# A change to a kernel

A Trainium2 kernel in Tile. Each change is traced through the code before it is run; then its result is given, and at the end why.

## The inputs

The reference program's inputs, by name, type and shape:

~~~text
L0_attn_x: float32 [16, 256, 128]
L0_attn_wq: float32 [128, 128]
L0_attn_bq: float32 [128]
L0_attn_wk: float32 [128, 128]
L0_attn_bk: float32 [128]
L0_attn_wv: float32 [128, 128]
L0_attn_bv: float32 [128]
L0_attn_wo: float32 [128, 128]
L0_attn_bo: float32 [128]
L0_attn_wi1: float32 [64, 128]
L0_attn_bi1: float32 [64]
L0_attn_wi2: float32 [1, 64]
L0_attn_bi2: float32 [1]
L0_ffn_wg: float32 [128, 8]
L0_ffn_w1: float32 [8, 128, 256]
L0_ffn_w3: float32 [8, 128, 256]
L0_ffn_w2: float32 [8, 256, 128]
L1_attn_w_qkv: float32 [128, 3072]
L1_attn_w_out: float32 [1024, 128]
L1_ffn_gate_w: float32 [8, 128]
L1_ffn_w_up: float32 [8, 256, 128]
L1_ffn_w_down: float32 [8, 128, 256]
L1_ffn_expert_bias: float32 [8]
L2_attn_Wq: float32 [128, 128]
L2_attn_Wk: float32 [128, 128]
L2_attn_Wv: float32 [128, 128]
L2_attn_Wqkv: float32 [384, 128]
L2_attn_bqkv: float32 [384]
L2_attn_Wop: float32 [32, 128]
L2_attn_W2: float32 [1, 32]
L2_attn_b2: float32 [1]
L2_ffn_w1_w: float32 [512, 128]
L2_ffn_w1_s: float32 [512]
L2_ffn_w2_w: float32 [512, 128]
L2_ffn_w2_s: float32 [512]
L2_ffn_h1_w: float32 [512, 512]
L2_ffn_h1_s: float32 [512]
L2_ffn_h2_w: float32 [512, 512]
L2_ffn_h2_s: float32 [512]
L2_ffn_w3_w: float32 [128, 512]
L2_ffn_w3_s: float32 [128]
L3_attn_Wq: float32 [128, 1024]
L3_attn_Wk: float32 [128, 1024]
L3_attn_Wv: float32 [128, 1024]
L3_attn_Wo: float32 [1024, 128]
L3_attn_bo: float32 [128]
L3_ffn_kernel: float32 [128, 128]
L3_ffn_bias: float32 [128]
L3_ffn_a: float32 [128, 16]
L3_ffn_b: float32 [16, 128]
~~~

## The kernel

This version passes the check below. Parts that the changes do not touch are left out, as marked.

~~~python
import math
from contextlib import ExitStack
import concourse.bass as bass
import concourse.tile as tile
from concourse import bass_isa, mybir
from concourse.masks import make_identity
from concourse._compat import with_exitstack
F32 = mybir.dt.float32
I32 = mybir.dt.int32
AF = mybir.ActivationFunctionType
ALU = mybir.AluOpType
AX = mybir.AxisListType
PSUM = bass.MemoryType.PSUM
DRAM = bass.MemoryType.DRAM
P = 128
D = 128
T = 4096
CT = 512
NC = T // CT
TT = CT // P
S = 256
EPS = 1e-5
BIG = 1e30
def bcast(ap, axis, n):
    ap = ap.unsqueeze(axis)
    shape = list(ap.shape)
    shape[axis] = n
    return ap.to_broadcast(shape)
class Ctx:
    def __init__(self, ctx, tc):
        self.tc, self.nc = tc, tc.nc
        self.const = ctx.enter_context(tc.tile_pool(name="const", bufs=1))
        self.xp = ctx.enter_context(tc.tile_pool(name="xp", bufs=10))
        self.ps = ctx.enter_context(tc.tile_pool(name="ps", bufs=2, space=PSUM))
        self.n_evac = 0
    def sc(self):
        return self.ps.tile([P, 2, 512], F32, tag="sc", name="sc")
    def tp(self):
        return self.ps.tile([P, 512], F32, tag="tp", name="tp")
    def mm(self):
        return self.ps.tile([P, 512], F32, tag="mm", name="mm")
    def evac(self, out, in_, scale=None, share=(0, 1)):
        on = share[self.n_evac % len(share)]
        self.n_evac += 1
        if on:
            self.nc.scalar.activation(out, in_, AF.Copy, scale=1.0 if scale is None else scale)
        elif scale is None:
            self.nc.vector.tensor_copy(out, in_)
        else:
            self.nc.vector.tensor_scalar(out, in_, scale, None, ALU.mult)
    def load(self, pool, name, shape, src):
        t = pool.tile(shape, F32, name=name)
        self.nc.sync.dma_start(t, src)
        return t
    def column(self, pool, name, vec, n=P):
        k = vec.shape[0] // n
        t = pool.tile([n, k], F32, name=name)
        with self.nc.allow_non_contiguous_dma(reason="a bias vector"):
            self.nc.sync.dma_start(t, vec.rearrange("(k p) -> p k", p=n))
        return t
    def row(self, pool, name, vec):
        t = pool.tile([P, vec.shape[0]], F32, name=name)
        self.nc.sync.dma_start(t, vec.partition_broadcast(P))
        return t
    def layernorm(self, pool, x, xn):
        nc = self.nc
        st = pool.tile([P, TT, 6], F32, tag="ln_st", name="ln_st")
        mv = pool.tile([P, TT, 2], F32, tag="ln_mv", name="ln_mv")
        for t in range(TT):
            nc.vector.bn_stats(st[:, t, :], x[:, t, :])
            nc.vector.bn_aggr(mv[:, t, :], st[:, t, :])
        v = pool.tile([P, TT], F32, tag="ln_v", name="ln_v")
        nc.vector.tensor_scalar(v, mv[:, :, 1], EPS, None, ALU.add)
        yi = pool.tile([P, TT], I32, tag="ln_y", name="ln_y")
        nc.vector.tensor_scalar(yi, v.bitcast(I32), -0.5, float(0x5F3759DF), ALU.mult, ALU.add)
        y = yi.bitcast(F32)
        h = pool.tile([P, TT], F32, tag="ln_h", name="ln_h")
        for _ in range(4):
            nc.vector.scalar_tensor_tensor(h, y, -0.5, y, ALU.mult, ALU.mult)
            nc.vector.tensor_tensor(h, h, v, ALU.mult)
            nc.vector.scalar_tensor_tensor(y, h, 1.5, y, ALU.add, ALU.mult)
        for t in range(TT):
            nc.vector.tensor_scalar(
                xn[:, t, :], x[:, t, :], mv[:, t, 0:1], y[:, t : t + 1], ALU.subtract, ALU.mult
            )
    def transpose4(self, dst, src):
        pt = self.tp()
        for t in range(4):
            self.nc.tensor.transpose(pt[:, t * P : (t + 1) * P], src[:, t, :], self.ident)
        self.evac(dst, pt)
    def sigmoid(self, pool, out, in_, neg_bias=0.0):
        nc = self.nc
        e = pool.tile(list(out.shape), F32, tag="sig_e", name="sig_e")
        nc.scalar.activation(e, in_, AF.Exp, scale=-1.0, bias=neg_bias)
        nc.vector.tensor_scalar(e, e, 1.0, None, ALU.add)
        nc.vector.reciprocal(out, e)
def make_consts(k):
    nc, const = k.nc, k.const
    def full(name, shape, val):
        t = const.tile(shape, F32, name=name)
        nc.gpsimd.memset(t, val)
        return t
    def keep(t, pattern, base, mult, op, fill):
        nc.gpsimd.affine_select(
            out=t, in_=t, pattern=pattern, compare_op=op, fill=fill, base=base, channel_multiplier=mult
        )
    k.ident = const.tile([P, P], F32, name="ident")
    make_identity(nc, k.ident)
    k.causal = full("causal", [P, 384], 0.0)
    keep(k.causal[:, 0:128], [[-1, 128]], 0, 1, ALU.is_ge, 1e9)
    keep(k.causal[:, 128:384], [[-1, 256]], 128, 1, ALU.is_ge, 1e9)
    k.sparse = full("sparse", [P, 384], 0.0)
    keep(k.sparse[:, 0:128], [[-1, 128]], 0, 1, ALU.is_ge, BIG)
    keep(k.sparse[:, 128:384], [[-1, 256]], 128, 1, ALU.is_ge, BIG)
    keep(k.sparse[:, 64:128], [[1, 64]], 64 + 16, -1, ALU.is_ge, BIG)
    keep(k.sparse[:, 192:384], [[1, 192]], 64 + 16 - 128, -1, ALU.is_ge, BIG)
    k.dist = const.tile([P, 384], F32, name="dist")
    nc.gpsimd.iota(k.dist[:, 0:256], [[1, 256]], base=0, channel_multiplier=-1, allow_small_or_imprecise_dtypes=True)
    keep(k.dist[:, 0:256], [[1, 256]], 0, -1, ALU.is_ge, 1e18)
    nc.gpsimd.tensor_copy(k.dist[:, 256:384], k.dist[:, 0:128])
    k.before8 = full("before8", [P, 8, 8], 1.0)
    keep(k.before8, [[1, 8], [-1, 8]], 0, 0, ALU.is_gt, 0.0)
KEEP = 76
NH0 = 16
NE = 8
CAP = 512
HID = 256
def layer0(k, a, x_out, load_next):
    tc, nc = k.tc, k.nc
    with ExitStack() as ctx:
        w = ctx.enter_context(tc.tile_pool(name="w0", bufs=1))
        keepp = ctx.enter_context(tc.tile_pool(name="keep0", bufs=NC))
        one = ctx.enter_context(tc.tile_pool(name="one0", bufs=1))
        p2 = ctx.enter_context(tc.tile_pool(name="p0", bufs=2))
        dram = ctx.enter_context(tc.tile_pool(name="dram0", bufs=1, space=DRAM))
        xn_d = dram.tile([T, D], F32, name="xn_d")
        acc_d = dram.tile([T, D], F32, name="acc_d")
        x_in = a["L0_attn_x"].rearrange("b s d -> (b s) d")
        def full(name, shape, val):
            t = w.tile(shape, F32, name=name)
            nc.gpsimd.memset(t, val)
            return t
        ones = full("ones", [P, P], 1.0)
        ustrict = full("ustrict", [P, P], 1.0)
        nc.gpsimd.affine_select(
            out=ustrict, in_=ustrict, pattern=[[1, P]], compare_op=ALU.is_gt, fill=0.0, base=0, channel_multiplier=-1
        )
        iota = w.tile([P, P], F32, name="iota")
        nc.gpsimd.iota(iota, [[1, P]], base=0, channel_multiplier=0, allow_small_or_imprecise_dtypes=True)
        tokid = w.tile([P, 32], F32, name="tokid")
        nc.gpsimd.iota(tokid, [[P, 32]], base=0, channel_multiplier=1, allow_small_or_imprecise_dtypes=True)
        before = full("before", [P, 2, S], 1.0)
        nc.gpsimd.affine_select(
            out=before, in_=before, pattern=[[P, 2], [-1, S]], compare_op=ALU.is_gt, fill=0.0, base=0,
            channel_multiplier=1,
        )
        hm = full("hm", [P, NH0], 1.0)
        nc.gpsimd.affine_select(
            out=hm, in_=hm, pattern=[[-8, NH0]], compare_op=ALU.is_ge, fill=0.0, base=0, channel_multiplier=1
        )
        nc.gpsimd.affine_select(
            out=hm, in_=hm, pattern=[[8, NH0]], compare_op=ALU.is_ge, fill=0.0, base=7, channel_multiplier=-1
        )
        xns, xnTs = [], []
        for c in range(NC):
            x = k.xp.tile([P, TT, D], F32, tag="x", name="x")
            nc.sync.dma_start(x, x_in[c * CT : (c + 1) * CT, :].rearrange("(t p) d -> p t d", p=P))
            if c == 0:
                wg = k.load(w, "wg", [P, NE], a["L0_ffn_wg"])
            xn = keepp.tile([P, TT, D], F32, tag="xn", name="xn")
            k.layernorm(p2, x, xn)
            nc.sync.dma_start(xn_d[c * CT : (c + 1) * CT, :].rearrange("(t p) d -> p t d", p=P), xn)
            xnT = keepp.tile([P, CT], F32, tag="xnT", name="xnT")
            k.transpose4(xnT, xn)
            xns.append(xn)
            xnTs.append(xnT)
        nc.sync.dma_start(acc_d, x_in)
        wq = k.load(w, "wq", [P, D], a["L0_attn_wqT"])
        wk = k.load(w, "wk", [P, D], a["L0_attn_wkT"])
        wv = k.load(w, "wv", [P, D], a["L0_attn_wvT"])
        wo = k.load(w, "wo", [P, D], a["L0_attn_woT"])
        wi1 = k.load(w, "wi1", [P, 64], a["L0_attn_wi1T"])
        wi2 = k.load(w, "wi2", [64, 1], a["L0_attn_wi2T"])
        wi2r = w.tile([64, P], F32, name="wi2r")
# ... lines 185 to 190 left out
        bo = k.row(w, "bo", a["L0_attn_bo"])
        w1 = k.load(w, "w1", [P, NE, HID], a["L0_ffn_w1"].rearrange("e d h -> d e h"))
        w3 = k.load(w, "w3", [P, NE, HID], a["L0_ffn_w3"].rearrange("e d h -> d e h"))
        w2 = k.load(w, "w2", [P, NE, 2, D], a["L0_ffn_w2"].rearrange("e (c p) d -> p e c d", p=P))
        load_next()
        sc = one.tile([P, NE, 32], F32, name="gate")
        for c in range(NC):
# ... lines 198 to 203 left out
            m = p2.tile([P, TT], F32, tag="g_m", name="g_m")
            nc.vector.tensor_reduce(m, lg, AX.X, ALU.max)
            e = p2.tile([P, TT, NE], F32, tag="g_e", name="g_e")
# ... lines 207 to 213 left out
        thr = one.tile([P, NE], I32, name="thr")
        nc.vector.memset(thr, 0)
        thr_f = thr.bitcast(F32)
        cnt = one.tile([P, NE], F32, name="cnt")
        for bit in range(29, -1, -1):
            cand = p2.tile([P, NE], I32, tag="cand", name="cand")
            nc.vector.tensor_single_scalar(cand, thr, 1 << bit, op=ALU.bitwise_or)
            ge = p2.tile([P, NE, 32], F32, tag="ge", name="ge")
# ... lines 222 to 225 left out
            inc = p2.tile([P, NE], I32, tag="inc", name="inc")
            nc.vector.tensor_scalar(inc, pc[:, :NE], float(CAP), float(1 << bit), ALU.is_ge, ALU.mult)
            nc.vector.tensor_tensor(thr, thr, inc, ALU.bitwise_or)
        def flat(t):
            return t.rearrange("p e t -> p (e t)")
        def prefix(mask):
            pp = k.mm()
            nc.tensor.matmul(pp[:, 0:256], lhsT=ones, rhs=flat(mask), start=True, stop=True)
            nc.tensor.matmul(pp[:, 256:512], lhsT=ustrict, rhs=flat(mask), start=True, stop=True)
            tot = pp[:, 0:256].rearrange("p (e t) -> p e t", e=NE)
            cur = p2.tile([P, NE, 32], F32, tag="pre", name="pre")
            nc.vector.memset(cur[:, :, 0:1], 0.0)
            nc.vector.tensor_copy(cur[:, :, 1:32], tot[:, :, 0:31])
            for step in (1, 2, 4, 8, 16):
                nxt = p2.tile([P, NE, 32], F32, tag="pre", name="pre")
# ... lines 241 to 243 left out
            out = p2.tile([P, NE, 32], F32, tag="prefix", name="prefix")
            nc.vector.tensor_tensor(flat(out), flat(cur), pp[:, 256:512], ALU.add)
            return out
        sel = one.tile([P, NE, 32], F32, name="sel")
        eq = one.tile([P, NE, 32], F32, name="eq")
# ... lines 249 to 253 left out
        need = one.tile([P, NE], F32, name="need")
# ... lines 255 to 260 left out
        fl = one.tile([P, NE, 32], F32, name="fl")
        pm = one.tile([P, NE, 32], F32, name="pm")
        nc.vector.tensor_scalar(fl, pos, 128.0, None, ALU.is_ge)
        for lim in (256.0, 384.0):
            nc.vector.scalar_tensor_tensor(flat(fl), flat(pos), lim, flat(fl), ALU.is_ge, ALU.add)
        nc.vector.scalar_tensor_tensor(flat(pm), flat(fl), -128.0, flat(pos), ALU.mult, ALU.add)
        vals = one.tile([P, NE, 32, 4, 2], F32, name="vals")
        for q in range(4):
            oh = p2.tile([P, NE, 32], F32, tag="ge", name="ohq")
# ... lines 270 to 273 left out
        def attention(c):
            xn, xnT = xns[c], xnTs[c]
            ph = k.mm()
            nc.tensor.matmul(ph[:64, :], lhsT=wi1, rhs=xnT, start=True, stop=True)
            hT = p2.tile([64, CT], F32, tag="hT", name="hT", bufs=1)
            nc.scalar.activation(hT, ph[:64, :], AF.Relu, bias=bi1[:, 0:1])
            pi = k.mm()
            nc.tensor.matmul(pi, lhsT=wi2r, rhs=hT, start=True, stop=True)
            imp = p2.tile([P, CT], F32, tag="imp", name="imp", bufs=1)
            nc.vector.tensor_scalar(imp, pi, bi2[:, 0:1], None, ALU.add)
            pcol = k.tp()
            for t in range(TT):
                nc.tensor.transpose(pcol[:, t : t + 1], imp[0:1, t * P : (t + 1) * P], k.ident[0:1, 0:1])
            col = p2.tile([P, TT], F32, tag="col", name="col")
            nc.vector.tensor_copy(col, pcol[:, :TT])
            r1 = p2.tile([P, TT], F32, tag="r1", name="r1")
            r2 = p2.tile([P, TT], F32, tag="r2", name="r2")
            for t in range(TT):
                seq = imp[:, (t // 2) * S : (t // 2 + 1) * S]
                junk = p2.tile([P, S], F32, tag="junk", name="junk")
                nc.vector.tensor_scalar(
                    junk, seq, col[:, t : t + 1], None, ALU.is_gt, ALU.add, accum_out=r1[:, t : t + 1]
                )
                junk = p2.tile([P, S], F32, tag="junk", name="junk")
# ... lines 298 to 303 left out
            for b in range(2):
                for i in range(2):
                    t = 2 * b + i
                    pick = p2.tile([P, KEEP], F32, tag="pick", name="pick")
                    nc.vector.tensor_scalar(pick, iota[:, :KEEP], r1[:, t : t + 1], None, ALU.is_equal)
                    nc.tensor.matmul(
                        px[:, b * KEEP : (b + 1) * KEEP], lhsT=xn[:, t, :], rhs=pick, start=(i == 0), stop=(i == 1)
                    )
            xsT = p2.tile([P, 2 * KEEP], F32, tag="xsT", name="xsT")
# ... lines 313 to 315 left out
            kT = p2.tile([P, 2 * KEEP], F32, tag="kT", name="kT")
            nc.vector.tensor_scalar(kT, pk[:, : 2 * KEEP], bk[:, 0:1], None, ALU.add)
            pq = k.mm()
            nc.tensor.matmul(pq, lhsT=wq, rhs=xnT, start=True, stop=True)
            qT = p2.tile([P, CT], F32, tag="qT", name="qT", bufs=1)
            nc.scalar.activation(qT, pq, AF.Identity, bias=bq[:, 0:1])
            o = p2.tile([P, TT, D], F32, tag="o", name="o", bufs=1)
            for b in range(2):
                pv = k.mm()
                nc.tensor.matmul(
                    pv[:KEEP, :D], lhsT=xsT[:, b * KEEP : (b + 1) * KEEP], rhs=wv, start=True, stop=True
                )
                v1 = p2.tile([P, NH0, 9], F32, tag="v1", name="v1")
                nc.gpsimd.memset(v1[:KEEP, :, 8:9], 1.0)
                nc.vector.tensor_tensor(
                    v1[:KEEP, :, 0:8], pv[:KEEP, :D].rearrange("p (h d) -> p h d", h=NH0),
                    bv[:KEEP, :].rearrange("p (h d) -> p h d", h=NH0), ALU.add,
                )
                kb = p2.tile([P, NH0, KEEP], F32, tag="kb", name="kb")
                nc.gpsimd.tensor_tensor(
                    kb, bcast(kT[:, b * KEEP : (b + 1) * KEEP], 1, NH0), bcast(hm, 2, KEEP), ALU.mult
                )
                for i in range(2):
                    t = 2 * b + i
                    po = k.mm()
                    for half in range(2):
# ... lines 342 to 349 left out
                        m = p2.tile([P, 2, 4], F32, tag="a_m", name="a_m")
                        nc.vector.tensor_reduce(m, s4, AX.X, ALU.max)
                        e = p2.tile([P, 8, KEEP], F32, tag="a_e", name="a_e")
# ... lines 353 to 356 left out
                        eT = p2.tile([P, 8, P], F32, tag="a_eT", name="a_eT")
# ... lines 358 to 372 left out
                    rs = p2.tile([P, NH0], F32, tag="a_rs", name="a_rs")
# ... lines 374 to 377 left out
            oT = p2.tile([P, CT], F32, tag="oT", name="oT", bufs=1)
            k.transpose4(oT, o)
            pw = k.mm()
            for t in range(TT):
                nc.tensor.matmul(
                    pw[:, t * P : (t + 1) * P], lhsT=oT[:, t * P : (t + 1) * P], rhs=wo, start=True, stop=True
                )
            r = k.xp.tile([P, TT, D], F32, tag="x", name="x")
            nc.vector.tensor_tensor(r, pw.rearrange("p (t d) -> p t d", t=TT), bcast(bo, 1, TT), ALU.add)
            attn_out.append(r)
        def expert(e):
            pix = k.mm()
            for t in range(32):
                oh = p2.tile([P, P], F32, tag="ohp", name="ohp", bufs=4)
                nc.vector.tensor_scalar(oh, iota, pm[:, e, t : t + 1], None, ALU.is_equal)
                nc.tensor.matmul(
                    pix[:8, :P], lhsT=vals[:, e, t, :, :].rearrange("p q v -> p (q v)"), rhs=oh,
                    start=(t == 0), stop=(t == 31),
                )
            ixT = p2.tile([8, P], F32, tag="ixT", name="ixT")
# ... lines 398 to 401 left out
            ids = p2.tile([P, 4], I32, tag="ids", name="ids")
            nc.vector.tensor_copy(ids, ixv[:, :, 0])
            scr = p2.tile([P, 4], F32, tag="scr", name="scr")
            nc.vector.tensor_copy(scr, ixv[:, :, 1])
            xr = p2.tile([P, 4, D], F32, tag="xr", name="xr")
            for q in range(4):
                nc.gpsimd.indirect_dma_start(
                    out=xr[:, q, :], out_offset=None, in_=xn_d,
                    in_offset=bass.IndirectOffsetOnAxis(ap=ids[:, q : q + 1], axis=0),
                )
                nc.vector.tensor_scalar(xr[:, q, :], xr[:, q, :], scr[:, q : q + 1], None, ALU.mult)
            xrT = p2.tile([P, CAP], F32, tag="xrT", name="xrT", bufs=1)
            k.transpose4(xrT, xr)
            g = p2.tile([P, 2, CAP], F32, tag="g", name="g", bufs=1)
            for hc in range(2):
                p1 = k.sc()
                nc.tensor.matmul(p1[:, 0, :], lhsT=w1[:, e, hc * P : (hc + 1) * P], rhs=xrT, start=True, stop=True)
                nc.tensor.matmul(p1[:, 1, :], lhsT=w3[:, e, hc * P : (hc + 1) * P], rhs=xrT, start=True, stop=True)
                sl = p2.tile([P, CAP], F32, tag="sl", name="sl", bufs=1)
                nc.scalar.activation(sl, p1[:, 0, :], AF.Silu)
                nc.vector.tensor_tensor(g[:, hc, :], p1[:, 1, :], sl, ALU.mult)
            py = k.mm()
            for q in range(4):
                for hc in range(2):
                    nc.tensor.matmul(
                        py[:, q * P : (q + 1) * P], lhsT=g[:, hc, q * P : (q + 1) * P], rhs=w2[:, e, hc, :],
                        start=(hc == 0), stop=(hc == 1),
                    )
            y = p2.tile([P, 4, D], F32, tag="y", name="y")
            k.evac(y.rearrange("p q d -> p (q d)"), py)
            for q in range(4):
                nc.gpsimd.indirect_dma_start(
                    out=acc_d, out_offset=bass.IndirectOffsetOnAxis(ap=ids[:, q : q + 1], axis=0),
                    in_=y[:, q, :], in_offset=None, compute_op=ALU.add,
                )
        for c in range(NC):
            attention(c)
            expert(c)
        for c in range(NC):
            xa = p2.tile([P, TT, D], F32, tag="xa", name="xa")
            nc.sync.dma_start(xa, acc_d[c * CT : (c + 1) * CT, :].rearrange("(t p) d -> p t d", p=P))
            nc.gpsimd.tensor_tensor(attn_out[c], attn_out[c], xa, ALU.add)
            x_out.append(attn_out[c])
def attention64(k, wk_, xnT, b, wq, wkk, wv, mask):
    nc = k.nc
    seq = slice(b * S, (b + 1) * S)
    oT = wk_.tile([P, 8, S], F32, tag="oT", name="oT")
    for g in range(4):
        pq = k.mm()
        for i in range(2):
            c0 = (2 * g + i) * P
            nc.tensor.matmul(pq[:, i * S : (i + 1) * S], lhsT=wq[:, c0 : c0 + P], rhs=xnT[:, seq], start=True, stop=True)
        qT = wk_.tile([P, 2, S], F32, tag="qT", name="qT")
        k.evac(qT.rearrange("p i s -> p (i s)"), pq, scale=-0.125, share=(1, 0))
        pk = k.mm()
        for i in range(2):
            c0 = (2 * g + i) * P
            nc.tensor.matmul(pk[:, i * S : (i + 1) * S], lhsT=wkk[:, c0 : c0 + P], rhs=xnT[:, seq], start=True, stop=True)
        kT = wk_.tile([P, 2, S], F32, tag="kT", name="kT")
        k.evac(kT.rearrange("p i s -> p (i s)"), pk, share=(1, 0))
        pv = k.mm()
        for t in range(2):
            t0 = b * S + t * P
            nc.tensor.matmul(
                pv[:, t * S : (t + 1) * S], lhsT=xnT[:, t0 : t0 + P], rhs=wv[:, g * 256 : (g + 1) * 256],
                start=True, stop=True,
            )
        v = wk_.tile([P, 2, 256], F32, tag="v", name="v")
        k.evac(v.rearrange("p t d -> p (t d)"), pv, share=(1, 0))
        sums = wk_.tile([P, 2, 4], F32, tag="sums", name="sums")
        po = k.mm()
        for i in range(2):
# ... lines 474 to 480 left out
            e = wk_.tile([P, 2, 384], F32, tag="e", name="e")
            mn = wk_.tile([P, 4], F32, tag="mn", name="mn")
            for qt, c0, c1 in ((0, 0, 128), (1, 128, 384)):
                for j in range(2):
                    m1 = mn[:, 2 * qt + j : 2 * qt + j + 1]
                    nc.vector.tensor_tensor_reduce(
                        out=e[:, j, c0:c1], in0=ps[:, j, c0:c1], in1=mask[:, c0:c1], scale=1.0, scalar=3e38,
                        op0=ALU.add, op1=ALU.min, accum_out=m1,
                    )
                    nc.scalar.activation(
# ... lines 491 to 493 left out
            for j in range(2):
# ... lines 495 to 497 left out
                eT = wk_.tile([P, 3, P], F32, tag="eT", name="eT", bufs=3)
# ... lines 499 to 506 left out
        o = wk_.tile([P, 2, 256], F32, tag="o", name="o")
        nc.vector.tensor_tensor(
            o.rearrange("p t (h d) -> p (t h) d", d=64), po.rearrange("p (h d) -> p h d", d=64),
            bcast(sums.rearrange("p t h -> p (t h)"), 2, 64), ALU.mult,
        )
        pt = k.tp()
        for i in range(2):
            for t in range(2):
                nc.tensor.transpose(
                    pt[:, i * S + t * P : i * S + (t + 1) * P], o[:, t, i * P : (i + 1) * P], k.ident
                )
        k.evac(oT[:, 2 * g : 2 * g + 2, :].rearrange("p i s -> p (i s)"), pt, share=(1, 0))
    return oT
def normalized(k, wk_, x):
    xn = wk_.tile([P, TT, D], F32, tag="xn", name="xn")
    k.layernorm(wk_, x, xn)
    xnT = wk_.tile([P, CT], F32, tag="xnT", name="xnT")
    k.transpose4(xnT, xn)
    return xnT
def layer1(k, wk_, w, x):
    nc = k.nc
    xnT = normalized(k, wk_, x)
    pg = k.mm()
    for t in range(TT):
        nc.tensor.matmul(
            pg[:, t * NE : (t + 1) * NE], lhsT=xnT[:, t * P : (t + 1) * P], rhs=w["gate"], start=True, stop=True
        )
    s = wk_.tile([P, TT, NE], F32, tag="g_s", name="g_s")
    k.sigmoid(wk_, s, pg[:, : TT * NE].rearrange("p (t e) -> p t e", e=NE))
    bs = wk_.tile([P, TT, NE], F32, tag="g_bs", name="g_bs")
    nc.vector.tensor_tensor(bs, s, bcast(w["ebias"], 1, TT), ALU.add)
    other, own = bcast(bs, 2, NE), bcast(bs, 3, NE)
    r4 = wk_.tile([P, TT, NE, NE], F32, tag="g_r4", name="g_r4", bufs=1)
    q4 = wk_.tile([P, TT, NE, NE], F32, tag="g_q4", name="g_q4", bufs=1)
    nc.vector.tensor_tensor(r4, other, own, ALU.is_equal)
    nc.vector.tensor_tensor(
        r4.rearrange("p t e f -> p t (e f)"), r4.rearrange("p t e f -> p t (e f)"),
        bcast(k.before8.rearrange("p e f -> p (e f)"), 1, TT), ALU.mult,
    )
    nc.vector.tensor_tensor(q4, other, own, ALU.is_gt)
    nc.vector.tensor_tensor(r4, r4, q4, ALU.add)
    rank = wk_.tile([P, TT, NE], F32, tag="g_rk", name="g_rk")
    nc.vector.tensor_reduce(rank, r4, AX.X, ALU.add)
    w2 = wk_.tile([P, TT, NE], F32, tag="g_w2", name="g_w2")
    fr = lambda t: t.rearrange("p t e -> p (t e)")
    nc.vector.scalar_tensor_tensor(fr(w2), fr(rank), 1.5, fr(s), ALU.is_lt, ALU.mult)
    nc.vector.tensor_tensor(w2, w2, w2, ALU.mult)
    acc = k.xp.tile([P, TT, D], F32, tag="x", name="x")
    for b in range(2):
        oT = attention64(k, wk_, xnT, b, w["qkv"][:, 0:1024], w["qkv"][:, 1024:2048], w["qkv"][:, 2048:3072], k.sparse)
        po = k.mm()
        for t in range(2):
            for p in range(8):
                nc.tensor.matmul(
                    po[:, t * P : (t + 1) * P], lhsT=oT[:, p, t * P : (t + 1) * P], rhs=w["out"][:, p, :],
                    start=(p == 0), stop=(p == 7),
                )
        nc.vector.tensor_tensor(
            acc[:, 2 * b : 2 * b + 2, :], po[:, 0:256].rearrange("p (t d) -> p t d", t=2),
            x[:, 2 * b : 2 * b + 2, :], ALU.add,
        )
    for e in range(NE):
        ph = k.sc()
        for hc in range(2):
            nc.tensor.matmul(ph[:, hc, :], lhsT=w["up"][:, e, hc * P : (hc + 1) * P], rhs=xnT, start=True, stop=True)
        r = wk_.tile([P, 2, CT], F32, tag="ff", name="ff_r", bufs=5)
        if e % 2:
            nc.scalar.activation(r, ph, AF.Relu)
        else:
            nc.vector.tensor_scalar(r, ph, 0.0, None, ALU.max)
        h = wk_.tile([P, 2, CT], F32, tag="ff", name="ff_h", bufs=5)
        nc.gpsimd.tensor_tensor(h, r, r, ALU.mult)
        py = k.mm()
        for t in range(TT):
            for hc in range(2):
                nc.tensor.matmul(
                    py[:, t * P : (t + 1) * P], lhsT=h[:, hc, t * P : (t + 1) * P], rhs=w["down"][:, e, hc, :],
                    start=(hc == 0), stop=(hc == 1),
                )
        for t in range(TT):
            nc.vector.scalar_tensor_tensor(
                acc[:, t, :], py[:, t * P : (t + 1) * P], w2[:, t, e : e + 1], acc[:, t, :], ALU.mult, ALU.add
            )
    return acc
NG = 4
DH = 32
HF = 512
def layer2(k, wk_, w, x):
    nc = k.nc
    xnT = normalized(k, wk_, x)
    pq = k.mm()
    nc.tensor.matmul(pq, lhsT=w["q"], rhs=xnT, start=True, stop=True)
    qin = wk_.tile([P, CT], F32, tag="o", name="qin")
    nc.vector.tensor_copy(qin, pq)
    rq = wk_.tile([P, CT], F32, tag="rq", name="rq", bufs=1)
    nc.scalar.activation(rq, qin, AF.Relu)
    ph = k.mm()
    nc.tensor.matmul(ph[:DH, :], lhsT=w["op"], rhs=rq, start=True, stop=True)
    hT = wk_.tile([DH, CT], F32, tag="hT", name="hT", bufs=1)
    nc.vector.tensor_copy(hT, ph[:DH, :])
    pd = k.tp()
    for t in range(TT):
        nc.tensor.matmul(pd[:, t : t + 1], lhsT=hT[:, t * P : (t + 1) * P], rhs=w["w2"], start=True, stop=True)
    dx = wk_.tile([P, TT], F32, tag="dx", name="dx")
    k.sigmoid(wk_, dx, pd[:, :TT], neg_bias=w["nb2"][:, 0:1])
    nc.vector.tensor_scalar(dx, dx, float(S), None, ALU.mult)
    reach = wk_.tile([P, NG, TT], F32, tag="reach", name="reach")
    for g in range(NG):
        nc.vector.tensor_scalar(reach[:, g, :], dx, float(32 << g), None, ALU.add)
    pq = k.mm()
    nc.tensor.matmul(pq, lhsT=w["qkv"][:, 0:P], rhs=qin, start=True, stop=True)
    qT = wk_.tile([P, CT], F32, tag="qT", name="qT2")
    nc.vector.tensor_scalar(qT, pq, w["bqkv"][:, 0:1], -2.0 / math.sqrt(S), ALU.add, ALU.mult)
    pk = k.mm()
    nc.tensor.matmul(pk, lhsT=w["qkv"][:, P : 2 * P], rhs=qin, start=True, stop=True)
    kT = wk_.tile([P, CT], F32, tag="kT", name="kT2")
    nc.scalar.activation(kT, pk, AF.Identity, bias=w["bqkv"][:, 1:2])
    pv = k.mm()
    for t in range(TT):
        nc.tensor.matmul(
            pv[:, t * P : (t + 1) * P], lhsT=qin[:, t * P : (t + 1) * P], rhs=w["qkv"][:, 2 * P : 3 * P],
            start=True, stop=True,
        )
    v = wk_.tile([P, TT, D], F32, tag="v", name="v2")
    nc.vector.tensor_tensor(v, pv.rearrange("p (t d) -> p t d", t=TT), bcast(w["bv"], 1, TT), ALU.add)
    acc = k.xp.tile([P, TT, D], F32, tag="x", name="x")
    for b in range(2):
        po = k.mm()
        sums = wk_.tile([P, 2, NG], F32, tag="sums", name="sums2")
        for gp in range(2):
            ps = k.sc()
            for q0, ks, c0, c1 in ((0, 0, 0, 256), (P, P, 256, 384)):
                for j in range(2):
                    g = 2 * gp + j
                    r = slice(DH * g, DH * g + DH)
                    nc.tensor.matmul(
                        ps[:, j, c0:c1], lhsT=qT[r, b * S + q0 : b * S + q0 + P],
# ... lines 644 to 646 left out
            e = wk_.tile([P, 2, 384], F32, tag="e", name="e2")
            mk = wk_.tile([P, 2, 384], F32, tag="mk", name="mk")
            mn = wk_.tile([P, 4], F32, tag="mn", name="mn2")
            for qt, c0, c1 in ((0, 0, 256), (1, 256, 384)):
                for j in range(2):
# ... lines 652 to 657 left out
                    nc.vector.tensor_tensor_reduce(
                        out=e[:, j, c0:c1], in0=ps[:, j, c0:c1], in1=mk[:, j, c0:c1], scale=1.0, scalar=3e38,
                        op0=ALU.add, op1=ALU.min, accum_out=m1,
                    )
                    nc.scalar.activation(
# ... lines 663 to 665 left out
            for j in range(2):
# ... lines 667 to 669 left out
                    nc.tensor.transpose(pt[:, n * P : (n + 1) * P], e[:, j, n * P : (n + 1) * P], k.ident)
                eT = wk_.tile([P, 3, P], F32, tag="eT", name="eT2", bufs=3)
                k.evac(eT.rearrange("p n q -> p (n q)"), pt[:, :384])
                gs = slice(g * DH, (g + 1) * DH)
                o0 = po[:, g * DH : (g + 1) * DH]
                nc.tensor.matmul(o0, lhsT=eT[:, 0, :], rhs=v[:, 2 * b, gs], start=True, stop=False)
                nc.tensor.matmul(o0, lhsT=eT[:, 1, :], rhs=v[:, 2 * b + 1, gs], start=False, stop=True)
                nc.tensor.matmul(
                    po[:, P + g * DH : P + (g + 1) * DH], lhsT=eT[:, 2, :], rhs=v[:, 2 * b + 1, gs],
                    start=True, stop=True,
                )
        nc.vector.reciprocal(sums, sums)
        o = wk_.tile([P, 2, D], F32, tag="o2", name="o2")
        nc.vector.tensor_tensor(
            o.rearrange("p t (g d) -> p (t g) d", d=DH), po[:, :256].rearrange("p (h d) -> p h d", d=DH),
            bcast(sums.rearrange("p t g -> p (t g)"), 2, DH), ALU.mult,
        )
        nc.gpsimd.tensor_tensor(acc[:, 2 * b : 2 * b + 2, :], o, x[:, 2 * b : 2 * b + 2, :], ALU.add)
    NF = HF // P
    def hidden():
        halves = [wk_.tile([P, 2, CT], F32, tag="ff", name=f"ff_{i}", bufs=5) for i in range(2)]
        return [halves[c // 2][:, c % 2, :] for c in range(NF)]
    ha = hidden()
    for m in range(NF):
        ph = k.sc()
        nc.tensor.matmul(ph[:, 0, :], lhsT=w["f1"][:, m * P : (m + 1) * P], rhs=xnT, start=True, stop=True)
        nc.tensor.matmul(ph[:, 1, :], lhsT=w["f2"][:, m * P : (m + 1) * P], rhs=xnT, start=True, stop=True)
        sl = wk_.tile([P, CT], F32, tag="ff_s", name="ff_s")
        nc.scalar.activation(sl, ph[:, 0, :], AF.Silu, scale=w["s1"][:, m : m + 1])
        nc.vector.scalar_tensor_tensor(ha[m], ph[:, 1, :], w["s2"][:, m : m + 1], sl, ALU.mult, ALU.mult)
    src = ha
    for wh, sh in (("h1", "sh1"), ("h2", "sh2")):
        dst = hidden()
        for m2 in range(NF // 2):
            ph = k.sc()
            for i in range(2):
                m = 2 * m2 + i
                for c in range(NF):
                    nc.tensor.matmul(
                        ph[:, i, :], lhsT=w[wh][:, c, m * P : (m + 1) * P], rhs=src[c],
                        start=(c == 0), stop=(c == NF - 1),
                    )
                nc.scalar.activation(dst[m], ph[:, i, :], AF.Gelu, scale=w[sh][:, m : m + 1])
        src = dst
    py = k.mm()
    for t in range(TT):
        for c in range(NF):
            nc.tensor.matmul(
                py[:, t * P : (t + 1) * P], lhsT=src[c][:, t * P : (t + 1) * P], rhs=w["f3"][:, c, :],
                start=(c == 0), stop=(c == NF - 1),
            )
    y = wk_.tile([P, TT, D], F32, tag="y2", name="y2", bufs=1)
    nc.vector.tensor_tensor(y, py.rearrange("p (t d) -> p t d", t=TT), bcast(w["s3"], 1, TT), ALU.mult)
    nc.vector.tensor_tensor(acc, acc, y, ALU.add)
    return acc
def quantized(k, pool, a):
    nc = k.nc
    kw = k.load(pool, "kw", [P, D], a["L3_ffn_kernel"])
    la = k.load(pool, "la", [16, D], a["L3_ffn_aT"])
    lb = k.load(pool, "lb", [16, D], a["L3_ffn_b"])
    m = pool.tile([P, 1], F32, name="q_m")
    nc.vector.tensor_reduce(m, kw, AX.X, ALU.max, apply_absolute_value=True)
    mx = pool.tile([P, 1], F32, name="q_mx")
    nc.gpsimd.partition_all_reduce(mx, m, P, bass_isa.ReduceOp.max)
    scale = pool.tile([P, 1], F32, name="q_scale")
    nc.vector.tensor_scalar(scale, mx, 1.0 / 7.0, None, ALU.mult)
    inv = pool.tile([P, 1], F32, name="q_inv")
    nc.vector.reciprocal(inv, scale)
    q = pool.tile([P, D], F32, name="q_q")
    nc.vector.tensor_scalar(q, kw, inv[:, 0:1], None, ALU.mult)
    nc.vector.tensor_scalar(q, q, 12582912.0, None, ALU.add)
    nc.vector.tensor_scalar(q, q, 12582912.0, None, ALU.subtract)
    nc.vector.tensor_scalar(q, q, 7.0, -8.0, ALU.min, ALU.max)
    pab = k.mm()
    nc.tensor.matmul(pab[:, :D], lhsT=la, rhs=lb, start=True, stop=True)
    weff = pool.tile([P, D], F32, name="weff")
    nc.vector.tensor_scalar(q, q, scale[:, 0:1], None, ALU.mult)
    nc.vector.tensor_tensor(weff, pab[:, :D], q, ALU.add)
    bias = k.row(pool, "bias3", a["L3_ffn_bias"])
    bo = k.row(pool, "bo3", a["L3_attn_bo"])
    nc.vector.tensor_tensor(bias, bias, bo, ALU.add)
    return weff, bias
def layer3(k, wk_, w, x, out):
    nc = k.nc
    xnT = normalized(k, wk_, x)
    res = k.xp.tile([P, TT, D], F32, tag="x", name="res")
    for b in range(2):
        oT = attention64(k, wk_, xnT, b, w["q"], w["k"], w["v"], k.causal)
        po = k.mm()
        for t in range(2):
            t0 = b * S + t * P
            nc.tensor.matmul(po[:, t * P : (t + 1) * P], lhsT=xnT[:, t0 : t0 + P], rhs=w["eff"], start=True, stop=False)
            for p in range(8):
                nc.tensor.matmul(
                    po[:, t * P : (t + 1) * P], lhsT=oT[:, p, t * P : (t + 1) * P], rhs=w["o"][:, p, :],
                    start=False, stop=(p == 7),
                )
        half = res[:, 2 * b : 2 * b + 2, :]
        nc.vector.tensor_tensor(
            half, po[:, 0:256].rearrange("p (t d) -> p t d", t=2), bcast(w["bias"], 1, 2), ALU.add
        )
        nc.gpsimd.tensor_tensor(half, half, x[:, 2 * b : 2 * b + 2, :], ALU.add)
    nc.sync.dma_start(out.rearrange("(t p) d -> p t d", p=P), res)
@with_exitstack
def tile_kernel(ctx: ExitStack, tc: tile.TileContext, a: dict, out: bass.AP):
    k = Ctx(ctx, tc)
    make_consts(k)
    wp1 = ctx.enter_context(tc.tile_pool(name="w1", bufs=1))
    w1 = {}
    def load1():
        w1["gate"] = k.load(wp1, "gate1", [P, NE], a["L1_ffn_gate_wT"])
        w1["ebias"] = k.row(wp1, "ebias", a["L1_ffn_expert_bias"])
        w1["qkv"] = k.load(wp1, "qkv1", [P, 3072], a["L1_attn_w_qkv"])
        w1["out"] = k.load(wp1, "out1", [P, 8, D], a["L1_attn_w_out"].rearrange("(c p) d -> p c d", p=P))
        w1["up"] = k.load(wp1, "up1", [P, NE, HID], a["L1_ffn_w_upT"].rearrange("e d h -> d e h"))
        w1["down"] = k.load(wp1, "down1", [P, NE, 2, D], a["L1_ffn_w_downT"].rearrange("e (c p) d -> p e c d", p=P))
    xs = []
    layer0(k, a, xs, load1)
    wp = ctx.enter_context(tc.tile_pool(name="w23", bufs=1))
    w2 = {
        "q": k.load(wp, "q2", [P, D], a["L2_attn_WqT"]),
        "op": k.load(wp, "op2", [P, DH], a["L2_attn_WopT"]),
        "w2": k.load(wp, "w22", [DH, 1], a["L2_attn_W2T"]),
        "nb2": k.row(wp, "nb2", a["L2_attn_b2"]),
        "qkv": k.load(wp, "qkv2", [P, 3 * D], a["L2_attn_WqkvT"]),
        "bqkv": k.column(wp, "bqkv", a["L2_attn_bqkv"]),
        "bv": k.row(wp, "bv2", a["L2_attn_bqkv"][2 * D : 3 * D]),
        "f1": k.load(wp, "f1", [P, HF], a["L2_ffn_w1_wT"]),
        "s1": k.column(wp, "s1", a["L2_ffn_w1_s"]),
        "f2": k.load(wp, "f2", [P, HF], a["L2_ffn_w2_wT"]),
        "s2": k.column(wp, "s2", a["L2_ffn_w2_s"]),
        "h1": k.load(wp, "h1", [P, 4, HF], a["L2_ffn_h1_wT"].rearrange("(c p) h -> p c h", p=P)),
        "sh1": k.column(wp, "sh1", a["L2_ffn_h1_s"]),
        "h2": k.load(wp, "h2", [P, 4, HF], a["L2_ffn_h2_wT"].rearrange("(c p) h -> p c h", p=P)),
        "sh2": k.column(wp, "sh2", a["L2_ffn_h2_s"]),
        "f3": k.load(wp, "f3", [P, 4, D], a["L2_ffn_w3_wT"].rearrange("(c p) d -> p c d", p=P)),
        "s3": k.row(wp, "s3", a["L2_ffn_w3_s"]),
    }
    tc.nc.vector.tensor_scalar(w2["nb2"], w2["nb2"], -1.0, None, ALU.mult)
    w3 = {
        "q": k.load(wp, "q3", [P, 1024], a["L3_attn_Wq"]),
        "k": k.load(wp, "k3", [P, 1024], a["L3_attn_Wk"]),
        "v": k.load(wp, "v3", [P, 1024], a["L3_attn_Wv"]),
        "o": k.load(wp, "o3", [P, 8, D], a["L3_attn_Wo"].rearrange("(c p) d -> p c d", p=P)),
    }
    w3["eff"], w3["bias"] = quantized(k, wp, a)
    wk_ = ctx.enter_context(tc.tile_pool(name="work", bufs=2))
    for c in range(NC):
        xs[c] = layer1(k, wk_, w1, xs[c])
    for c in range(NC):
        xs[c] = layer2(k, wk_, w2, xs[c])
    for c in range(NC):
        layer3(k, wk_, w3, xs[c], out[c * CT : (c + 1) * CT, :])
_PLAIN = [
    "L0_attn_x", "L0_attn_bq", "L0_attn_bk", "L0_attn_bv", "L0_attn_bo", "L0_attn_bi1", "L0_attn_bi2",
    "L0_ffn_wg", "L0_ffn_w1", "L0_ffn_w3", "L0_ffn_w2", "L1_attn_w_qkv", "L1_attn_w_out", "L1_ffn_expert_bias",
    "L2_attn_bqkv", "L2_attn_b2", "L2_ffn_w1_s", "L2_ffn_w2_s", "L2_ffn_h1_s", "L2_ffn_h2_s", "L2_ffn_w3_s",
    "L3_attn_Wq", "L3_attn_Wk", "L3_attn_Wv", "L3_attn_Wo", "L3_attn_bo", "L3_ffn_kernel", "L3_ffn_bias", "L3_ffn_b",
]
_TURNED = [
    "L0_attn_wq", "L0_attn_wk", "L0_attn_wv", "L0_attn_wo", "L0_attn_wi1", "L0_attn_wi2", "L1_ffn_gate_w",
    "L1_ffn_w_up", "L1_ffn_w_down", "L2_attn_Wq", "L2_attn_Wqkv", "L2_attn_Wop", "L2_attn_W2", "L2_ffn_w1_w",
    "L2_ffn_w2_w", "L2_ffn_h1_w", "L2_ffn_h2_w", "L2_ffn_w3_w", "L3_ffn_a",
]
def kernel(**inputs):
    import numpy as _np
    import concourse.bacc as _bacc
    import concourse.tile as _tile
    from concourse import mybir as _mybir
    from concourse.bass_utils import run_bass_kernel_spmd as _run
    nc = _bacc.Bacc("TRN2", target_bir_lowering=False, num_devices=1)
    given = {name: _np.asarray(inputs[name]) for name in _PLAIN}
    given |= {f"{name}T": _np.swapaxes(_np.asarray(inputs[name]), -1, -2) for name in _TURNED}
    arrays, args = {}, {}
    for name, v in given.items():
        v = _np.ascontiguousarray(v)
        arrays[f"in_{name}"] = v
        args[name] = nc.dram_tensor(f"in_{name}", v.shape, _mybir.dt.from_np(v.dtype), kind="ExternalInput").ap()
    out = nc.dram_tensor("out_dram", (T, D), _mybir.dt.float32, kind="ExternalOutput").ap()
    with _tile.TileContext(nc) as tc:
        tile_kernel(tc, args, out)
    r = _run(nc, [arrays], core_ids=[0])
    return r.results[0]["out_dram"].reshape(16, 256, 128)
~~~

## The check

Each version is built for the chip and then run in the instruction-level simulator with its race detector on. The run must end, and the outputs must be finite and agree with the reference within bounds. A version can fail by a data race, a semaphore race, a deadlock, NaN or inf, wrong values, a read of memory that it has not written, or a refusal by the build. The simulator fills memory that was never written with NaN and refuses most reads of bytes that still belong to an earlier tile. Tile gives a tile its slot at its first write; tiles of one tag take their slots in the order in which the code first writes them, while other ready work may be reordered; a deadlock over slots is found when the kernel is built.

## Change 1, to the kernel above

~~~diff
--- before.py
+++ after.py
@@ -442,10 +442,9 @@
             nc.sync.dma_start(xa, acc_d[c * CT : (c + 1) * CT, :].rearrange("(t p) d -> p t d", p=P))
             nc.gpsimd.tensor_tensor(attn_out[c], attn_out[c], xa, ALU.add)
             x_out.append(attn_out[c])
-def attention64(k, wk_, xnT, b, wq, wkk, wv, mask):
+def attention64(k, wk_, oT, xnT, b, wq, wkk, wv, mask):
     nc = k.nc
     seq = slice(b * S, (b + 1) * S)
-    oT = wk_.tile([P, 8, S], F32, tag="oT", name="oT")
     for g in range(4):
         pq = k.mm()
         for i in range(2):
@@ -516,16 +515,23 @@
                     pt[:, i * S + t * P : i * S + (t + 1) * P], o[:, t, i * P : (i + 1) * P], k.ident
                 )
         k.evac(oT[:, 2 * g : 2 * g + 2, :].rearrange("p i s -> p (i s)"), pt, share=(1, 0))
-    return oT
+        yield 8.0
 def normalized(k, wk_, x):
-    xn = wk_.tile([P, TT, D], F32, tag="xn", name="xn")
+    xn = wk_.tile([P, TT, D], F32, tag="xn", name="xn", bufs=1)
     k.layernorm(wk_, x, xn)
-    xnT = wk_.tile([P, CT], F32, tag="xnT", name="xnT")
+    xnT = wk_.tile([P, CT], F32, tag="xnT", name="xnT", bufs=3)
     k.transpose4(xnT, xn)
     return xnT
-def layer1(k, wk_, w, x):
+def weave(lanes):
+    lanes = [[iter(steps), total, 0.0] for steps, total in lanes if total]
+    while lanes:
+        lane = min(lanes, key=lambda v: v[2] / v[1])
+        try:
+            lane[2] += next(lane[0])
+        except StopIteration:
+            lanes.remove(lane)
+def gate1(k, wk_, w, xnT):
     nc = k.nc
-    xnT = normalized(k, wk_, x)
     pg = k.mm()
     for t in range(TT):
         nc.tensor.matmul(
@@ -551,9 +557,14 @@
     fr = lambda t: t.rearrange("p t e -> p (t e)")
     nc.vector.scalar_tensor_tensor(fr(w2), fr(rank), 1.5, fr(s), ALU.is_lt, ALU.mult)
     nc.vector.tensor_tensor(w2, w2, w2, ALU.mult)
-    acc = k.xp.tile([P, TT, D], F32, tag="x", name="x")
+    return w2
+def attention1(k, wk_, w, x, xnT, acc):
+    nc = k.nc
     for b in range(2):
-        oT = attention64(k, wk_, xnT, b, w["qkv"][:, 0:1024], w["qkv"][:, 1024:2048], w["qkv"][:, 2048:3072], k.sparse)
+        oT = wk_.tile([P, 8, S], F32, tag="oT", name="oT")
+        yield from attention64(
+            k, wk_, oT, xnT, b, w["qkv"][:, 0:1024], w["qkv"][:, 1024:2048], w["qkv"][:, 2048:3072], k.sparse
+        )
         po = k.mm()
         for t in range(2):
             for p in range(8):
@@ -565,6 +576,9 @@
             acc[:, 2 * b : 2 * b + 2, :], po[:, 0:256].rearrange("p (t d) -> p t d", t=2),
             x[:, 2 * b : 2 * b + 2, :], ALU.add,
         )
+        yield 3.0
+def moe1(k, wk_, w, w2, xnT, y):
+    nc = k.nc
     for e in range(NE):
         ph = k.sc()
         for hc in range(2):
@@ -584,14 +598,17 @@
                     start=(hc == 0), stop=(hc == 1),
                 )
         for t in range(TT):
-            nc.vector.scalar_tensor_tensor(
-                acc[:, t, :], py[:, t * P : (t + 1) * P], w2[:, t, e : e + 1], acc[:, t, :], ALU.mult, ALU.add
-            )
-    return acc
+            if e == 0:
+                nc.vector.tensor_scalar(y[:, t, :], py[:, t * P : (t + 1) * P], w2[:, t, 0:1], None, ALU.mult)
+            else:
+                nc.vector.scalar_tensor_tensor(
+                    y[:, t, :], py[:, t * P : (t + 1) * P], w2[:, t, e : e + 1], y[:, t, :], ALU.mult, ALU.add
+                )
+        yield 3.5
 NG = 4
 DH = 32
 HF = 512
-def layer2(k, wk_, w, x):
+def layer2(k, wk_, w, x, acc):
     nc = k.nc
     xnT = normalized(k, wk_, x)
     pq = k.mm()
@@ -629,7 +646,7 @@
         )
     v = wk_.tile([P, TT, D], F32, tag="v", name="v2")
     nc.vector.tensor_tensor(v, pv.rearrange("p (t d) -> p t d", t=TT), bcast(w["bv"], 1, TT), ALU.add)
-    acc = k.xp.tile([P, TT, D], F32, tag="x", name="x")
+    yield 5.0
     for b in range(2):
         po = k.mm()
         sums = wk_.tile([P, 2, NG], F32, tag="sums", name="sums2")
@@ -678,6 +695,7 @@
                     po[:, P + g * DH : P + (g + 1) * DH], lhsT=eT[:, 2, :], rhs=v[:, 2 * b + 1, gs],
                     start=True, stop=True,
                 )
+            yield 3.0
         nc.vector.reciprocal(sums, sums)
         o = wk_.tile([P, 2, D], F32, tag="o2", name="o2")
         nc.vector.tensor_tensor(
@@ -697,6 +715,7 @@
         sl = wk_.tile([P, CT], F32, tag="ff_s", name="ff_s")
         nc.scalar.activation(sl, ph[:, 0, :], AF.Silu, scale=w["s1"][:, m : m + 1])
         nc.vector.scalar_tensor_tensor(ha[m], ph[:, 1, :], w["s2"][:, m : m + 1], sl, ALU.mult, ALU.mult)
+        yield 1.7
     src = ha
     for wh, sh in (("h1", "sh1"), ("h2", "sh2")):
         dst = hidden()
@@ -710,6 +729,7 @@
                         start=(c == 0), stop=(c == NF - 1),
                     )
                 nc.scalar.activation(dst[m], ph[:, i, :], AF.Gelu, scale=w[sh][:, m : m + 1])
+                yield 3.5
         src = dst
     py = k.mm()
     for t in range(TT):
@@ -721,7 +741,7 @@
     y = wk_.tile([P, TT, D], F32, tag="y2", name="y2", bufs=1)
     nc.vector.tensor_tensor(y, py.rearrange("p (t d) -> p t d", t=TT), bcast(w["s3"], 1, TT), ALU.mult)
     nc.vector.tensor_tensor(acc, acc, y, ALU.add)
-    return acc
+    yield 3.5
 def quantized(k, pool, a):
     nc = k.nc
     kw = k.load(pool, "kw", [P, D], a["L3_ffn_kernel"])
@@ -752,9 +772,10 @@
 def layer3(k, wk_, w, x, out):
     nc = k.nc
     xnT = normalized(k, wk_, x)
-    res = k.xp.tile([P, TT, D], F32, tag="x", name="res")
+    res = wk_.tile([P, TT, D], F32, tag="res", name="res", bufs=1)
     for b in range(2):
-        oT = attention64(k, wk_, xnT, b, w["q"], w["k"], w["v"], k.causal)
+        oT = wk_.tile([P, 8, S], F32, tag="oT", name="oT")
+        yield from attention64(k, wk_, oT, xnT, b, w["q"], w["k"], w["v"], k.causal)
         po = k.mm()
         for t in range(2):
             t0 = b * S + t * P
@@ -769,6 +790,7 @@
             half, po[:, 0:256].rearrange("p (t d) -> p t d", t=2), bcast(w["bias"], 1, 2), ALU.add
         )
         nc.gpsimd.tensor_tensor(half, half, x[:, 2 * b : 2 * b + 2, :], ALU.add)
+        yield 3.8
     nc.sync.dma_start(out.rearrange("(t p) d -> p t d", p=P), res)
 @with_exitstack
 def tile_kernel(ctx: ExitStack, tc: tile.TileContext, a: dict, out: bass.AP):
@@ -814,12 +836,27 @@
     }
     w3["eff"], w3["bias"] = quantized(k, wp, a)
     wk_ = ctx.enter_context(tc.tile_pool(name="work", bufs=2))
-    for c in range(NC):
-        xs[c] = layer1(k, wk_, w1, xs[c])
-    for c in range(NC):
-        xs[c] = layer2(k, wk_, w2, xs[c])
-    for c in range(NC):
-        layer3(k, wk_, w3, xs[c], out[c * CT : (c + 1) * CT, :])
+    acc1, acc2, y1 = {}, {}, {}
+    def heads(c):
+        if c - 2 >= 0:
+            yield from layer3(k, wk_, w3, acc2[c - 2], out[(c - 2) * CT : (c - 1) * CT, :])
+        if c < NC:
+            yield from attention1(k, wk_, w1, xs[c], xn1[c], acc1[c])
+    def units(c):
+        if 0 <= c - 1 < NC:
+            acc2[c - 1] = wk_.tile([P, TT, D], F32, tag="acc", name="acc2", bufs=4)
+            yield from layer2(k, wk_, w2, acc1[c - 1], acc2[c - 1])
+        if c < NC:
+            y1[c] = wk_.tile([P, TT, D], F32, tag="y1", name="y1", bufs=1)
+            yield from moe1(k, wk_, w1, gate1(k, wk_, w1, xn1[c]), xn1[c], y1[c])
+    xn1 = {}
+    for c in range(NC + 2):
+        if c < NC:
+            xn1[c] = normalized(k, wk_, xs[c])
+            acc1[c] = wk_.tile([P, TT, D], F32, tag="acc", name="acc1", bufs=4)
+        weave([(heads(c), 70.0 * (c >= 2) + 70.0 * (c < NC)), (units(c), 52.0 * (1 <= c <= NC) + 28.0 * (c < NC))])
+        if c < NC:
+            tc.nc.gpsimd.tensor_tensor(acc1[c], acc1[c], y1[c], ALU.add)
 _PLAIN = [
     "L0_attn_x", "L0_attn_bq", "L0_attn_bk", "L0_attn_bv", "L0_attn_bo", "L0_attn_bi1", "L0_attn_bi2",
     "L0_ffn_wg", "L0_ffn_w1", "L0_ffn_w3", "L0_ffn_w2", "L1_attn_w_qkv", "L1_attn_w_out", "L1_ffn_expert_bias",
~~~

### Trace

1. Hunks in order.
- `attention64` takes `oT` as a parameter and becomes a generator (`yield 8.0` per g).
- `normalized`: tag xn gets bufs=1, tag xnT gets bufs=3.
- `weave` is new: it picks the lane with the lowest progress.
- `layer1` splits into `gate1`, `attention1` and `moe1`. The MoE sum goes into a new tile `y` instead of `acc`.
- `layer2` takes `acc` and gets yields. `layer3` gets `res` from the work pool (tag res, bufs=1) and yields.
- `tile_kernel`: tag acc with bufs=4, tag y1 with bufs=1, a loop of NC+2 trips, and a final GpSimd add `acc1[c] += y1[c]`.

2. Python flow.
- c=0: `heads` total is 70 and runs only `attention1`. `units` total is 28 and runs only `gate1`/`moe1`.
- c=2: `heads` runs layer3(0) then attention1(2). `units` runs layer2(1) then moe1(2).
- c=8: layer3(6) and layer2(7).
- c=9: layer3(7). The `units` total is 0, so `if total` drops the lane.
- `xn1` is defined below the closures but before any body runs. `acc2[7]` is set at c=8 and read at c=9. Every chunk passes each stage once.

3. Are the values still the same? `moe1` at e=0 writes `y[:, t, :]` by `tensor_scalar`, and later e add to it, so y is fully written before any read. `attention1` writes both halves of `acc1`. The closing add stands after `weave`, so it follows both in code order, and layer2 of that chunk is traced one trip later. Only the rounding order of the sum moves. The PSUM source with an SBUF column scalar is legal on VectorE. The new GpSimd add has only SBUF operands, which respects the rule in the Trainium skill's PSUM page that GpSimd cannot touch PSUM.

4. Tag acc, four slots. At trip c, layer2 reads acc1[c-1] and layer3 reads acc2[c-2], while acc2[c-1] and acc1[c] are first written. That makes exactly four. At trip c+1 the first two have had their last reader in trip c, so two slots come free for acc2[c] and acc1[c+1]. The `tile()` call for acc1[c] comes early, but the slot is taken only at the first write, and either order of first writes fits four.

5. Tag xnT, three slots. At c=2, xn1[2] is written first, then layer3's xnT, then layer2's xnT. Layer2 keeps its own until `w["f1"]`/`w["f2"]`, and xn1[2] lives until moe1 and attention1 end. Three are live. At c=3 all three have seen their last readers. Tag xn has one slot, but `k.transpose4(xnT, xn)` is its last reader and no yield lies inside `normalized`, so the next xn simply waits for that transpose.

6. Do tiles held across layer2's yields starve the other lane? Layer2 holds one each of qT, kT and v (bufs=2) from before `yield 5.0` until the b loop ends. Attention64 needs one of each per g and releases it before `yield 8.0`. One held plus one rotating fits two slots. `sums2` is held across the gp yields while attention64's `sums` dies within its g, which fits as well. `qin` shares tag o, but its last use is the pv matmul before the first yield. Tags e, mn and eT are not held over a yield on the printed lines. Tag reach belongs to layer2 alone.

7. Tag ff: only the units lane uses it. Layer2 holds src 2 + dst 2 = 4 of 5. For the h2 destination, `ha` has had its last reader in the h1 loop. Moe1 starts after layer2 ends. Tag oT is used only by the heads lane, one after another, with two slots. y1 and res have one slot each: the reader of y1[c] (the closing add) and the DMA of `res` both precede the next first write in code order.

8. PSUM: sc takes 2×2 banks, tp 2 and mm 2, so 8. Layer2's `po` is held over `yield 3.0`, leaving one mm slot for attention64. There pq is evacuated, then pk, then pv, and `po` is written only once `v` has been evacuated. The chain moves through one slot. The h1/h2 loop has `yield 3.5` inside `for i`, so `ph` (sc) is held over it. Attention64's scores take the other sc slot; the line allocating them is left out, so that part rests on the `ps[:, j, ...]` uses.

9. Can a woven instruction fall inside an open accumulation group? In layer2 every `yield` follows a matmul with stop=True on the printed lines, and each live PSUM tile has its own banks. The Trainium skill's PSUM page says `first_mm` clears bits only in its own bank and quadrants, so heads-lane groups do not disturb layer2's `po`.

10. Space, in bytes per partition, rounded to 32. Layer0's pools have closed by this phase.
- const: 512+1536+1536+1536+256 = 5376. xp: 10×2048 = 20480.
- w1: 32+32+12288+4096+8192+8192 = 32832.
- w23: the layer2 weights come to 25952, the four layer3 matrices 16384, and `quantized` 3712, together 46048.
- work: ln 448, sig_e 256, xn 2048, xnT 6144, oT 16384, qT/kT/v 12288, sums 64, e 6144, mn 64, eT 4608, o 4096, gate tiles 3072, ff 20480, rq 2048, hT 2048, dx 64, reach 128, mk 6144, o2 2048, ff_s 4096, y2 2048, acc 8192, y1 2048, res 2048. Sum 107008.
- Total 211744. The Trainium skill's SBUF page gives about 208 KiB usable, about 212,800, which leaves about 1,100 bytes.

11. Could unseen lines add a tile? Parts of attention64 and layer2 are left out. Their printed neighbours already name e, mk, mn and eT, and nothing printed uses another SBUF tile. The sum fits, narrowly.

12. xp afterwards: layer0's eight `attn_out` tiles are only read now, by `normalized` and `attention1`. Nothing later asks for an xp slot, so ten suffice.

13. Weighing: no access was found before its write, and at every first write a slot is free once earlier code has finished, so no slot cycle appears. The riskiest new access is layer2's read of `v`, qT and kT across its yields beside attention64's tiles of those tags; attention64's last use of each before `yield 8.0` closes it. The remaining doubt is the margin of about 1,100 bytes. The forecast is that the version passes.

Verdict before the run: it passes the check (chance of passing: 86 in 100).

### Result

The version passed the check. It also gave the right result on a Trainium2 chip.

## Why change 1 passed

A near version deadlocked:

~~~text
DeadlockException: Deadlock detected!
Tile xnT_7649 (needed by I-7655, InstActivation from kernel.py::46) is waiting for a slot of tag 'xnT' (without tag= or offset=, a tile's tag is its name) of pool 'work' (bufs=2); all of that tag's slots are held by xnT_7475, xnT_7515.
If the tiles on a line above must be live at the same time, raise bufs= for their tag or give some of them another tag.
  line 886, in kernel: with _tile.TileContext(nc) as tc:
~~~

From that version to this one:

~~~diff
--- before.py
+++ after.py
@@ -518,7 +518,7 @@
         yield 8.0
 def normalized(k, wk_, x):
-    xn = wk_.tile([P, TT, D], F32, tag="xn", name="xn")
+    xn = wk_.tile([P, TT, D], F32, tag="xn", name="xn", bufs=1)
     k.layernorm(wk_, x, xn)
-    xnT = wk_.tile([P, CT], F32, tag="xnT", name="xnT")
+    xnT = wk_.tile([P, CT], F32, tag="xnT", name="xnT", bufs=3)
     k.transpose4(xnT, xn)
     return xnT
@@ -773,5 +773,5 @@
     nc = k.nc
     xnT = normalized(k, wk_, x)
-    res = k.xp.tile([P, TT, D], F32, tag="x", name="res")
+    res = wk_.tile([P, TT, D], F32, tag="res", name="res", bufs=1)
     for b in range(2):
         oT = wk_.tile([P, 8, S], F32, tag="oT", name="oT")
@@ -845,8 +845,8 @@
     def units(c):
         if 0 <= c - 1 < NC:
-            acc2[c - 1] = k.xp.tile([P, TT, D], F32, tag="x", name="x")
+            acc2[c - 1] = wk_.tile([P, TT, D], F32, tag="acc", name="acc2", bufs=4)
             yield from layer2(k, wk_, w2, acc1[c - 1], acc2[c - 1])
         if c < NC:
-            y1[c] = wk_.tile([P, TT, D], F32, tag="y1", name="y1")
+            y1[c] = wk_.tile([P, TT, D], F32, tag="y1", name="y1", bufs=1)
             yield from moe1(k, wk_, w1, gate1(k, wk_, w1, xn1[c]), xn1[c], y1[c])
     xn1 = {}
@@ -854,5 +854,5 @@
         if c < NC:
             xn1[c] = normalized(k, wk_, xs[c])
-            acc1[c] = k.xp.tile([P, TT, D], F32, tag="x", name="x")
+            acc1[c] = wk_.tile([P, TT, D], F32, tag="acc", name="acc1", bufs=4)
         weave([(heads(c), 70.0 * (c >= 2) + 70.0 * (c < NC)), (units(c), 52.0 * (1 <= c <= NC) + 28.0 * (c < NC))])
         if c < NC:
~~~

The tag that the message names is xnT. At c=2, `xn1[c] = normalized(k, wk_, xs[c])` comes first. `weave` breaks its tie toward heads, so layer3's `normalized` follows, then layer2's.

Each of the three tiles has readers later in code: `attention1` and `moe1` read xn1[2], `attention64` and the `w["eff"]` matmul read layer3's tile, and the `w["f1"]`/`w["f2"]` matmuls read layer2's. `bufs=3` gives each a slot. By c=3 all three have their last readers behind them, so the count does not grow.

The near version left the tag at the pool's bufs=2. Its message says xnT_7649 waits for a slot while xnT_7475 and xnT_7515 hold both. Those are likely xn1[2] and layer3's tile, with layer2's tile waiting. Layer3's remaining work is woven behind layer2's in the shared tags, so its release likely stands behind the waiting write.

The deciding rule, that a tag's tiles take slots in code order of first write, comes from the stated check; the slot shortage comes from the message. Xn's `bufs=1` is safe because `k.transpose4(xnT, xn)` is its last reader and no yield lies inside `normalized`. Whether the near version's xp and y1 choices would have failed alone is not run.

The trace in hindsight. The forecast was right. Step 5 decided it: three live xnT tiles at c=2, three slots. Step 10 recounts: 5376 + 20480 + 32832 + 46048 + 107008 = 211744, leaving about 1,100 of about 212,800, and the build's acceptance settles that open margin. Step 13 names `v`, qT and kT as the riskiest, though the near run shows xnT was the tag that broke; step 5 had already closed it. Step 4 counts four tiles touched per trip; in code order layer3's reads of acc2[c-2] precede the first write of acc1[c], so four slots suffice. Steps 6, 8 and 11 leaned partly on left-out lines of `attention64` and `layer2`; the pass shows that no slot deadlock arises there.

To carry over. When generators are woven so that several layers run in one trip, count for every shared tag the tiles whose last reader comes after the next first write in code order, across both lanes and the tile made before the weave, and compare that with `bufs`.
